# A change to a kernel

A Trainium2 kernel in raw Bass. Each change is traced through the code before it is run; then its result is given, and at the end why.

## The inputs

From the reference program:

~~~python
kernel_name = 'mk_adaln_d1_jaxref_r8_967b26'
~~~

The reference program's inputs, by name, type and shape:

~~~text
L0_attn_x: float32 [1, 2048, 128]
L0_attn_w_qkv: float32 [384, 128]
L0_attn_w_gated: float32 [128, 128]
L0_attn_w_proj: float32 [128, 128]
L0_attn_gn_weight: float32 [128]
L0_attn_gn_bias: float32 [128]
L0_ffn_weight_q: int8 [128, 128]
L0_ffn_weight_scale: float32 [128]
L0_ffn_bias: float32 [128]
L0_c: float32 [1, 128]
L0_wmod: float32 [128, 768]
~~~

## The kernel

This version passes the check below. Parts that the changes do not touch are left out, as marked.

~~~python
from contextlib import ExitStack
import numpy as np
import concourse.bass as bass
from concourse import mybir
F32 = mybir.dt.float32
BF16 = mybir.dt.bfloat16
I32 = mybir.dt.int32
ALU = mybir.AluOpType
ACT = mybir.ActivationFunctionType
AX = mybir.AxisListType
P = 128
T = 2048
C = 128
H, D = 16, 8
L = 32
NJ = P // L
NG = H // NJ
TILES = T // P
GT = 2
GROUPS = TILES // GT
# ... lines 21 to 33 stand in the diff
    _n += _w
CONSTS = _n
# ... lines 36 to 67 stand in the diff
def build(nc, x, wqkv, wgate, wproj, gnw, gnb, wq8, wscale, fbias, cvec, wmod, consts, out):
    with ExitStack() as ctx:
        def sb(name, shape, dt=F32):
            return ctx.enter_context(nc.sbuf_tensor(name, shape, dt))
        def sem(name):
            return ctx.enter_context(nc.semaphore(name))
        X = sb("X", [P, TILES, C])
        K = sb("K", [P, CONSTS])
        Wqkv = sb("Wqkv", [C, 3 * C])
        Wg = sb("Wg", [C, C])
# ... lines 78 to 83 left out
        const = {k: K[:, a:b] for k, (a, b) in AT.items()}
# ... lines 85 to 103 left out
        st1 = sb("st1", [P, TILES, 6])
        mv1 = sb("mv1", [P, TILES, 2])
        ve1 = sb("ve1", [P, TILES])
        rs1 = sb("rs1", [P, TILES])
        XN = sb("XN", [P, 2, GT, C])
        HT = sb("HT", [C, GROUPS, GW])
        SG = sb("SG", [C, T])
        T1 = sb("T1", [P, 2, 2 * C])
# ... lines 112 to 125 stand in the diff
        gmv = sb("gmv", [C, 2])
        ghead = sb("ghead", [C, 2])
        nmw = sb("nmw", [C, 1])
        WpW = sb("WpW", [C, C])
        WpB = sb("WpB", [C, C])
        WpN = sb("WpN", [C, C])
        WA = sb("WA", [C, C])
# ... lines 133 to 138 left out
        st2 = sb("st2", [P, TILES, 6])
        mv2 = sb("mv2", [P, TILES, 2])
        ve2 = sb("ve2", [P, TILES])
        rs2 = sb("rs2", [P, TILES])
        nb2 = sb("nb2", [P, TILES])
# ... lines 144 to 146 left out
        am = sb("am", [P, TILES])
        xs = sb("xs", [P, TILES])
        rx = sb("rx", [P, TILES])
        U = sb("U", [P, 2, GT, C])
        rbias = sb("rbias", [P, 2])
        XQ = sb("XQ", [C, 2, GW], BF16)
# ... lines 153 to 155 left out
        pH = bank("pH")
        pQ = [bank("pQ0"), bank("pQ1")]
        pR = bank("pR")
        pK = bank("pK")
        pA = [bank("pA0"), bank("pA1")]
        pY = bank("pY")
        pP = [pA[0], pA[1], pY, pH]
        pU = [pR, pK]
        pF = [pQ[0], pQ[1]]
        pT = [pA[0], pA[1]]
        pL = [pY, pH]
        x_loaded = [sem(f"x_loaded{g}") for g in range(GROUPS)]
        consts_loaded = sem("consts_loaded")
        ident_loaded = sem("ident_loaded")
        mod_loaded = sem("mod_loaded")
        mod_rows_loaded = sem("mod_rows_loaded")
        weights_loaded = sem("weights_loaded")
        out_weights_loaded = sem("out_weights_loaded")
        qg_zeroed, vb_zeroed, vx_zeroed = sem("qg_zeroed"), sem("vb_zeroed"), sem("vx_zeroed")
        silu_ready, silu_rows = sem("silu_ready"), sem("silu_rows")
        mod_psum, mcol_ready, mrow_ready = sem("mod_psum"), sem("mcol_ready"), sem("mrow_ready")
# ... lines 177 to 192 stand in the diff
        gate_ready, prep_step, gated_y = sem("gate_ready"), sem("prep_step"), sem("gated_y")
        wa_ready, wb_ready = sem("wa_ready"), sem("wb_ready")
        proj_psum, x2_ready = sem("proj_psum"), sem("x2_ready")
        xb_ready = sem("xb_ready")
        ln2_stats, ln2_mv, ln2_ve, ln2_rstd = sem("ln2_stats"), sem("ln2_mv"), sem("ln2_ve"), sem("ln2_rstd")
        nb2_ready = sem("nb2_ready")
        z_ready, zc_ready, h2_ready = sem("z_ready"), sem("zc_ready"), sem("h2_ready")
        amax_ready, xs_ready, rx_ready = sem("amax_ready"), sem("xs_ready"), sem("rx_ready")
        u_ready, u_psum, xq_ready = sem("u_ready"), sem("u_psum"), sem("xq_ready")
        ffn_psum, out_ready = sem("ffn_psum"), sem("out_ready")
        out_stored = [sem(f"out_stored{b}") for b in range(4)]
        last_stored = sem("last_stored")
# ... lines 205 to 208 left out
        def _(sp):
            def load_x(g):
                sp.dma_start(X[:, GT * g:GT * g + GT, :], x_tiles[:, GT * g:GT * g + GT, :]).then_inc(x_loaded[g], 16)
            load_x(0)
            sp.dma_start(Cc[:], cvec).then_inc(mod_loaded, 16)
            sp.dma_start(Wmod[:, 0:2 * C], wmod[:, 0:2 * C]).then_inc(mod_loaded, 16)
            sp.dma_start(K[:, 0:P], consts[:, 0:P]).then_inc(ident_loaded, 16)
            sp.dma_start(Wqkv[:], wqkv).then_inc(weights_loaded, 16)
            load_x(1)
            sp.dma_start(K[:, P:CONSTS], consts[:, P:CONSTS]).then_inc(consts_loaded, 16)
            sp.dma_start(Wg[:], wgate).then_inc(weights_loaded, 16)
            load_x(2)
            sp.dma_start(Wmod[:, 2 * C:6 * C], wmod[:, 2 * C:6 * C]).then_inc(mod_rows_loaded, 16)
            for g in range(3, GROUPS):
                load_x(g)
            sp.dma_start(Wp[:], wproj).then_inc(out_weights_loaded, 16)
            sp.dma_start(W8[:], wq8).then_inc(out_weights_loaded, 16)
            sp.dma_start(Gn[:, 0:1], gnw).then_inc(out_weights_loaded, 16)
# ... lines 227 to 243 stand in the diff
            for i in range(GT):
                n = GT * (GROUPS - 1) + i
                sp.wait_ge(out_ready, n + 1)
                sp.dma_start(out_tiles[:, n, :], OUT[:, (GROUPS - 1) % 4, i, :]).then_inc(last_stored, 16)
            for b in range(4):
                sp.wait_ge(out_stored[b], 16 * ((GROUPS - 2 - b) // 4 + 1))
            sp.wait_ge(last_stored, 16 * GT)
        @block.gpsimd
        def _(pool):
            pool.memset(expo[:], -0.5)
            pool.memset(rbias[:, 0:1], ROUND)
            pool.memset(rbias[:, 1:2], -ROUND)
            pool.memset(VX[:], 0.0).then_inc(vx_zeroed, 1)
            def ln1_root(g):
                t = slice(GT * g, GT * g + GT)
                pool.wait_ge(ln1_mv, GT * (g + 1))
# ... lines 260 to 265 stand in the diff
                pool.tensor_tensor(rs2[:, t], ve2[:, t], expo[:], ALU.pow).then_inc(ln2_rstd, 1)
            def add_rotations(g):
                for i in range(GT):
# ... lines 269 to 275 stand in the diff
                pool.wait_ge(y_ready, g + 1)
                pool.wait_ge(g_ready, g + 1)
                t = slice(GW * g, GW * g + GW)
                pool.tensor_tensor(SGY[:, t], Y[:, t], SG[:, t], ALU.mult).then_inc(gated_y, 1)
            def gated_weights():
                pool.wait_ge(gate_ready, 2)
                pool.tensor_tensor(gscale[:], Frow[:, 0, :], gate[:, 1, :], ALU.mult).then_inc(prep_step, 1)
                pool.tensor_tensor(WpG[:], Wp[:], gate[:, 0, :], ALU.mult).then_inc(prep_step, 1)
                pool.tensor_tensor(gbias[:], Frow[:, 1, :], gate[:, 1, :], ALU.mult).then_inc(gates_ready, 1)
                pool.wait_ge(prep_step, 1)
                pool.tensor_tensor(wf[:], wf0[:], gscale[:], ALU.mult).then_inc(prep_step, 1)
            def normed_weights():
                pool.wait_ge(prep_step, 2)
                pool.tensor_scalar(WpW[:], WpG[:], Gn[:, 0:1], None, ALU.mult).then_inc(gates_ready, 1)
                pool.tensor_scalar(WpB[:], WpG[:], Gn[:, 1:2], None, ALU.mult).then_inc(gates_ready, 1)
            def split_weights(k):
                part, rest, after = [(0, wf, wf1), (1, wf1, wf2), (2, wf2, None)][k]
                pool.wait_ge(prep_step, 3 + 2 * k)
                ins = pool.tensor_copy(wpart[:, part, :], rest[:])
                if after is None:
                    ins.then_inc(gates_ready, 1)
                else:
                    ins.then_inc(prep_step, 1)
                    pool.wait_ge(prep_step, 4 + 2 * k)
                    pool.tensor_tensor(after[:], rest[:], wpart[:, part, :], ALU.subtract).then_inc(prep_step, 1)
            pool.memset(QG[:, 0], 0.0)
            ln1_root(0)
            ln1_root(1)
# ... lines 304 to 312 stand in the diff
                    add_rotations(g + 2)
                if g + 4 < GROUPS:
                    ln1_root(g + 4)
                if g == 3:
# ... lines 317 to 323 left out
            for g in range(EARLY, GROUPS):
                gate_y(g)
            def add_bias(g):
                if g >= 6:
                    pool.wait_ge(out_ready, GT * (g - 5))
                pool.tensor_tensor(XB[:, g % 6], X2[:, g % 6], gbias[:, None, :].to_broadcast([P, GT, C]),
                                   ALU.add).then_inc(xb_ready, 1)
            def add_shift(g):
# ... lines 332 to 334 left out
                pool.tensor_tensor(H2[:, g % 3], ZC[:, g % 2], mrow[:, 1:2, :].to_broadcast([P, GT, C]), ALU.add)\
# ... lines 336 to 350 left out
        def _(act):
            act.wait_ge(mod_loaded, 32)
            act.activation(silu_c[:], Cc[:], ACT.Silu).then_inc(silu_ready, 1)
            def norm_in(g):
                act.wait_ge(mcol_ready, 2)
                act.wait_ge(ht_psum, g + 1)
                act.activation(HT[:, g, :], pH[:, 0:GW], ACT.Identity, bias=mcol[:, 0:1], scale=mcol[:, 1:2])\
# ... lines 358 to 364 stand in the diff
                act.activation(SG[:, t:t + 2 * GW], pQ[k][:], ACT.Silu).then_inc(g_ready, 2)
            def spread_k(g):
                act.wait_ge(consts_loaded, 16)
                act.wait_ge(kt_psum, g + 1)
# ... lines 369 to 416 stand in the diff
                act.wait_ge(proj_psum, g + 1)
                if g >= 6:
                    act.wait_ge(xb_ready, g - 5)
                    act.wait_ge(zc_ready, g - 5)
                act.copy(X2[:, g % 6], pP[g % 4][:, 0:GW].rearrange("p (i c) -> p i c", i=GT)).then_inc(x2_ready, 1)
            def normed_x(g):
# ... lines 423 to 425 left out
                for i in range(GT):
                    n = GT * g + i
                    act.activation(Z[:, g % 2, i, :], X2[:, g % 6, i, :], ACT.Identity, bias=nb2[:, n:n + 1],
                                   scale=rs2[:, n:n + 1]).then_inc(z_ready, 1)
            def quantize(g):
# ... lines 431 to 434 left out
                for i in range(GT):
                    n = GT * g + i
                    act.activation(U[:, b, i, :], H2[:, g % 3, i, :], ACT.Identity, bias=rbias[:, 0:1],
                                   scale=rx[:, n:n + 1]).then_inc(u_ready, 1)
# ... lines 439 to 442 left out
            def unbias(g):
# ... lines 444 to 447 left out
                act.activation(XQ[:, b, :], pU[b][:, 0:GW], ACT.Identity, bias=rbias[:, 1:2]).then_inc(xq_ready, 1)
# ... lines 449 to 451 left out
            act.activation(WA[:], WpW[:], ACT.Copy, scale=grs[:]).then_inc(wa_ready, 1)
# ... lines 453 to 475 left out
        def _(dve):
            def ln1(g):
                dve.wait_ge(x_loaded[g], 16)
                for i in range(GT):
                    n = GT * g + i
                    dve.bn_stats(st1[:, n, :], X[:, n, :]).then_inc(ln1_stats, 1)
                for i in range(GT):
                    n = GT * g + i
                    dve.wait_ge(ln1_stats, n + 1)
# ... lines 485 to 555 stand in the diff
            def gates(k):
                raw = mrow[:, ::3, :]
                if k == 0:
                    dve.wait_ge(mrow_ready, 1)
                    dve.scalar_tensor_tensor(gate_abs[:], raw, -1.0, raw, ALU.mult, ALU.max).then_inc(mod_step, 1)
                    dve.tensor_scalar(gate_sgn[:], raw, 0.0, 2.0, ALU.is_ge, ALU.mult).then_inc(mod_step, 1)
                elif k == 1:
                    dve.tensor_scalar(cb1[:], mrow[:, 2, :], 1.0, None, ALU.add)
                    dve.wait_ge(mod_step, 4)
                    dve.tensor_scalar(gate_big[:], gate_abs[:], 0.25, None, ALU.max).then_inc(mod_step, 1)
                else:
                    dve.wait_ge(mod_step, 5)
                    dve.scalar_tensor_tensor(gate[:], gate_sgn[:], -1.0, gate_big[:], ALU.add, ALU.mult)\
                        .then_inc(gate_ready, 1)
                    dve.wait_ge(out_weights_loaded, 16 * 6)
# ... lines 571 to 576 stand in the diff
            dve.tensor_copy(mcol[:, 0:1], pA[0][:, 0:1]).then_inc(mcol_ready, 1)
            dve.tensor_scalar(mcol[:, 1:2], pA[0][:, 1:2], 1.0, None, ALU.add).then_inc(mcol_ready, 1)
            ln1(1)
            dve.wait_ge(silu_ready, 1)
# ... lines 581 to 629 stand in the diff
            dve.wait_ge(gn_step, 1)
            dve.scalar_tensor_tensor(gmv[:, 1:2], gmv[:, 0:1], gmv[:, 0:1], gmv[:, 1:2], ALU.mult, ALU.add)\
                .then_inc(gn_step, 1)
            dve.wait_ge(gn_psum, 1)
            dve.tensor_copy(ghead[:], pR[:, 0:2]).then_inc(gn_step, 1)
            dve.wait_ge(gn_step, 3)
            dve.tensor_scalar(gsq[:], ghead[:, 0:1], ghead[:, 0:1], LN_EPS, ALU.mult, ALU.subtract)\
                .then_inc(gn_step, 1)
            dve.tensor_tensor(nmw[:], ghead[:, 0:1], Gn[:, 0:1], ALU.mult).then_inc(gn_step, 1)
            dve.wait_ge(gn_step, 4)
            dve.scalar_tensor_tensor(gve[:], ghead[:, 1:2], -1.0, gsq[:], ALU.mult, ALU.subtract).then_inc(gn_ve, 1)
            dve.wait_ge(gn_step, 5)
            dve.wait_ge(gates_ready, 3)
            dve.tensor_scalar(WpN[:], WpG[:], nmw[:], None, ALU.mult).then_inc(gn_step, 1)
            dve.wait_ge(gn_step, 6)
            dve.wait_ge(gn_rstd, 1)
            dve.scalar_tensor_tensor(WB[:], WpN[:], grs[:], WpB[:], ALU.mult, ALU.add).then_inc(wb_ready, 1)
            def shift(g):
                t = slice(GT * g, GT * g + GT)
                dve.wait_ge(ln2_rstd, g + 1)
                dve.scalar_tensor_tensor(nb2[:, t], mv2[:, t, 0], -1.0, rs2[:, t], ALU.mult, ALU.mult)\
# ... lines 651 to 659 left out
            def variance(g):
                t = slice(GT * g, GT * g + GT)
                dve.wait_ge(ln2_mv, GT * (g + 1))
                dve.tensor_scalar(ve2[:, t], mv2[:, t, 1], LN_EPS, None, ALU.add).then_inc(ln2_ve, 1)
            def modulate(g):
# ... lines 665 to 667 left out
                dve.tensor_tensor(ZC[:, g % 2], Z[:, g % 2], cb1[:, None, :].to_broadcast([P, GT, C]), ALU.mult)\
                    .then_inc(zc_ready, 1)
            def finish(g, i):
# ... lines 671 to 675 left out
                dve.scalar_tensor_tensor(OUT[:, g % 4, i, :], pF[b][:, P * i:P * i + P], xs[:, n:n + 1],
                                         XB[:, g % 6, i, :], ALU.mult, ALU.add).then_inc(out_ready, 1)
# ... lines 678 to 682 left out
            def scale(g):
# ... lines 684 to 713 left out
            scale(last - 2)
# ... lines 715 to 718 left out
            scale(last - 1)
            inverse(last - 1)
            absmax(last)
            scale(last)
# ... lines 723 to 728 left out
            for i in range(GT):
# ... lines 730 to 733 left out
                dve.scalar_tensor_tensor(OUT[:, last % 4, i, :], pL[i][:, 0:P], xs[:, n:n + 1],
                                         XB[:, last % 6, i, :], ALU.mult, ALU.add).then_inc(out_ready, 1)
        @block.tensor
        def _(pe):
            ident = const["ident"]
            def keep_warm(n):
                for _ in range(n):
                    pe.matmul(pA[1][:, 0:P], warm[:], warm[:], start=True, stop=True)
            pe.wait_ge(warm_zeroed, 1)
            keep_warm(9)
            pe.wait_ge(mod_loaded, 32)
            pe.wait_ge(silu_ready, 1)
            pe.matmul(pA[0][:, 0:1], Wmod[:, 0:C], silu_c[:], start=True, stop=True)
# ... lines 747 to 757 stand in the diff
            def project_qkv(g, i):
                n = GT * g + i
                pe.wait_ge(weights_loaded, 32)
# ... lines 761 to 778 stand in the diff
                pe.matmul(pQ[k][:, GW * half:GW * half + GW], Wg[:], HT[:, g, :], start=True, stop=True)\
# ... lines 780 to 810 stand in the diff
                    pe.wait_ge(a_ready, n - 1)
                for m in range(NJ):
                    t = slice(P * i + L * m, P * i + L * m + L)
                    ins = pe.matmul(pA[n % 2][:, P * m:P * m + P],
                                    KX[:, b, NJ * i + m, :, :].rearrange("p j s -> p (j s)"), QG[:, b, :, t],
                                    start=True, stop=True)
                ins.then_inc(a_psum, 1)
            def times_v(g, i):
                b, n = g % 2, GT * g + i
                pe.wait_ge(a_ready, n + 1)
# ... lines 821 to 836 stand in the diff
            transpose_x(0)
            keep_warm(2)
            for i in range(GT):
                project_qkv(0, i)
            transpose_x(1)
# ... lines 842 to 884 stand in the diff
                b = g % 4
                if g == 2:
                    pe.wait_ge(y_ready, GROUPS)
                if g == 3:
                    pe.wait_ge(ht_ready, GROUPS)
                if g >= 4:
                    pe.wait_ge(x2_ready, g - 3)
                pe.matmul(pP[b][:, 0:GW], ident, X[:, GT * g:GT * g + GT, :].rearrange("p i c -> p (i c)"),
                          start=True, stop=False, skip_group_check=True)
            def project_out(g):
                b = g % 4
                pe.wait_ge(gated_y, g + 1)
                for i in range(GT):
                    t = slice(GW * g + P * i, GW * g + P * i + P)
                    dst = pP[b][:, P * i:P * i + P]
                    pe.matmul(dst, SG[:, t], WB[:], start=False, stop=False, skip_group_check=True)
                    ins = pe.matmul(dst, SGY[:, t], WA[:], start=False, stop=True, skip_group_check=True)
                ins.then_inc(proj_psum, 1)
            def transpose_u(g):
# ... lines 904 to 907 left out
                for i in range(GT):
                    ins = pe.transpose(pU[b][:, P * i:P * i + P], U[:, b, i, :], ident)
                ins.then_inc(u_psum, 1)
            def feed_forward(g):
# ... lines 912 to 915 left out
                for i in range(GT):
                    for w in range(3):
                        ins = pe.matmul(pF[b][:, P * i:P * i + P], XQ[:, b, P * i:P * i + P], wpart[:, w, :],
                                        start=(w == 0), stop=(w == 2))
                ins.then_inc(ffn_psum, 1)
            residual(3)
            late_gate(EARLY)
# ... lines 923 to 925 left out
            pe.matmul(pR[:, 0:2], const["heads"], gmv[:], start=True, stop=True).then_inc(gn_psum, 1)
# ... lines 927 to 950 left out
            def feed_forward_tile(i):
                pe.wait_ge(xq_ready, GROUPS - 1 + i + 1)
                for w in range(3):
                    ins = pe.matmul(pL[i][:, 0:P], XQ[:, (GROUPS - 1) % 2, P * i:P * i + P], wpart[:, w, :],
# ... lines 955 to 961 left out
def kernel(**inputs):
# ... lines 963 to 966 left out
    rows = np.concatenate([order, C + order, 2 * C + np.arange(C)])
# ... lines 968 to 988 left out
~~~

## The check

Each version is built for the chip and then run in the instruction-level simulator with its race detector on. The run must end, and the outputs must be finite and agree with the reference within bounds. A version can fail by a data race, a semaphore race, a deadlock, NaN or inf, wrong values, a read of memory that it has not written, or a refusal by the build. The simulator fills memory that was never written with NaN and refuses most reads of bytes that still belong to an earlier tile.

## Change 1, to the kernel above

~~~diff
--- before.py
+++ after.py
@@ -21,13 +21,12 @@
 GW = GT * P
 NC = GW // L
 EARLY = 4
-SLOTS = NC + 1
+BLOCKS = NJ + 1
 LN_EPS = 1e-5
 Q_EPS = 1e-6
 Q_MAX = 127.0
 ROUND = 12582912.0
-WIDTHS = dict(ident=P, ropec=TILES * 2 * D, ropes=TILES * 2 * D, mask=P, qdec=L, vdec=H, jmask=NJ, kmask=L,
-              decay=SLOTS, heads=P)
+WIDTHS = dict(ident=P, ropec=2 * C, ropes=2 * C, carry=P, mask=L, kmask=L, jmask=NJ, heads=P)
 AT, _n = {}, 0
 for _k, _w in WIDTHS.items():
     AT[_k] = (_n, _n + _w)
@@ -36,32 +35,32 @@
 def constants():
     gamma = 1.0 - 2.0 ** (-5.0 - np.arange(H))
     half = np.arange(0, D, 2, dtype=np.float32)
-    inv_freq = (np.float32(1.0) / np.float32(10000.0) ** (half / np.float32(D))).astype(np.float32)
-    t = np.arange(T, dtype=np.float32)
-    angle = (t[:, None] * inv_freq[None, :]).astype(np.float32).astype(np.float64)
-    scale = ((half + 0.4 * D) / (1.4 * D))[None, :].astype(np.float64) ** ((t - T // 2) / 512.0)[:, None]
-    cos, sin = np.cos(angle), np.sin(angle)
+    freq = (np.float32(1.0) / np.float32(10000.0) ** (half / np.float32(D))).astype(np.float64)
+    step = ((half + 0.4 * D) / (1.4 * D)).astype(np.float64) ** (1.0 / 512.0)
+    growth = gamma[:, None] * step[None, :]
+    p = np.arange(P)
+    def frame(fn, sign):
+        return fn(p[:, None] * freq[None, :])[:, None, :] * growth[None] ** (sign * p[:, None, None])
     def table(first, second):
-        return np.concatenate([first, second], axis=1)
-    ropec = np.stack([table(cos * scale, cos * scale), table(cos / scale, cos / scale)], axis=1)
-    ropes = np.stack([table(-sin * scale, sin * scale), table(-sin / scale, sin / scale)], axis=1)
-    by_tile = lambda a: a.reshape(TILES, P, 2 * D).transpose(1, 0, 2).reshape(P, TILES * 2 * D)
-    p = np.arange(P)
-    pos = np.arange(L)
+        return np.stack([first, second], axis=2).reshape(P, C)
+    cq, sq, ck, sk = frame(np.cos, 1.0), frame(np.sin, 1.0), frame(np.cos, -1.0), frame(np.sin, -1.0)
+    scale = D ** -0.5
+    carry = np.zeros((H, 2, D // 2, H, 2, D // 2))
+    for h in range(H):
+        for i in range(D // 2):
+            cos, sin, by = np.cos(P * freq[i]), np.sin(P * freq[i]), growth[h, i] ** P
+            carry[h, 0, i, h, 0, i] = carry[h, 1, i, h, 1, i] = by * cos
+            carry[h, 1, i, h, 0, i] = by * sin
+            carry[h, 0, i, h, 1, i] = -by * sin
     head_of = p // D
-    j, s = p // L, p % L
-    head = NJ * np.arange(NG)[None, :] + j[:, None]
-    mask = (pos[None, None, :] >= s[:, None, None]) * gamma[head][:, :, None] ** (-float(L)) * D ** -0.5
     c = {
         "ident": np.eye(P),
-        "ropec": by_tile(ropec),
-        "ropes": by_tile(ropes),
-        "mask": mask.reshape(P, P),
-        "qdec": gamma[head_of][:, None] ** pos[None, :],
-        "vdec": gamma[None, :] ** (L - p % L)[:, None],
+        "ropec": np.concatenate([scale * table(cq, cq), table(ck, ck)], axis=1),
+        "ropes": np.concatenate([scale * table(-sq, sq), table(-sk, sk)], axis=1),
+        "carry": carry.reshape(P, P),
+        "mask": np.arange(L)[None, :] >= (p % L)[:, None],
+        "kmask": (head_of % NJ)[:, None] == (np.arange(L) // D)[None, :],
         "jmask": (head_of % NJ)[:, None] == np.arange(NJ)[None, :],
-        "kmask": ((head_of % NJ)[:, None] == (pos // D)[None, :]) * D ** -0.5,
-        "decay": np.where(np.arange(SLOTS)[None, :] == 0, 0.0, gamma[head_of][:, None] ** float(L)),
         "heads": (head_of[:, None] == head_of[None, :]) / -float(D),
     }
     return np.concatenate([np.asarray(c[k], np.float32) for k in WIDTHS], axis=1)
@@ -112,14 +111,13 @@
         T2 = sb("T2", [P, 2, 2 * C])
         QK = sb("QK", [P, 2, GT, 2 * C])
         VD = sb("VD", [P, 2, GT, C])
+        QT = sb("QT", [C, 2, GW])
         QG = sb("QG", [C, 2, NG, GW])
         KX = sb("KX", [C, 2, NC, NJ, L])
-        VX = sb("VX", [P, 2, NC, NG, L])
-        VB = sb("VB", [P, 2, GT, NJ, C])
+        VX = sb("VX", [P, 2, NC * NG, NJ, D])
+        VB = sb("VB", [P, 2, NJ, GT, C])
         AM = sb("AM", [P, 3, NJ * P])
-        KV = sb("KV", [C, 2, L, SLOTS])
-        SC = sb("SC", [C, 2, L, SLOTS])
-        DEC = sb("DEC", [C, L, SLOTS])
+        SC = sb("SC", [C, 4, BLOCKS, L])
         Y = sb("Y", [C, T])
         SGY = sb("SGY", [C, T])
         gst = sb("gst", [C, GROUPS, 6])
@@ -177,16 +175,18 @@
         mod_step = sem("mod_step")
         gates_ready = sem("gates_ready")
         ln1_stats, ln1_mv, ln1_ve, ln1_rstd = sem("ln1_stats"), sem("ln1_mv"), sem("ln1_ve"), sem("ln1_rstd")
+        xn_first = sem("xn_first")
         xn_ready, ht_psum, ht_ready = sem("xn_ready"), sem("ht_psum"), sem("ht_ready")
         qkv_psum = sem("qkv_psum")
         g_psum, g_ready = sem("g_psum"), sem("g_ready")
         rope_parts, qk_ready, vd_ready = sem("rope_parts"), sem("qk_ready"), sem("vd_ready")
         qt_psum, kt_psum, kx_ready = sem("qt_psum"), sem("kt_psum"), sem("kx_ready")
-        qg_first, qg_ready = sem("qg_first"), sem("qg_ready")
+        qt_ready, qg_loaded = sem("qt_ready"), [sem("qg_loaded0"), sem("qg_loaded1")]
         warm_zeroed = sem("warm_zeroed")
         vb_loaded = [sem("vb_loaded0"), sem("vb_loaded1")]
-        vx_ready = sem("vx_ready")
-        kv_psum, kv_ready, states_ready = sem("kv_psum"), sem("kv_ready"), sem("states_ready")
+        vj_psum, vx_ready = sem("vj_psum"), sem("vx_ready")
+        states_zeroed = sem("states_zeroed")
+        kv_psum, states_ready = sem("kv_psum"), sem("states_ready")
         a_psum, a_ready, y_partial = sem("a_psum"), sem("a_ready"), sem("y_partial")
         y_psum, y_ready, gn_stats = sem("y_psum"), sem("y_ready"), sem("gn_stats")
         gn_step, gn_psum, gn_ve, gn_rstd = sem("gn_step"), sem("gn_psum"), sem("gn_ve"), sem("gn_rstd")
@@ -227,17 +227,32 @@
             sp.dma_start(Gn[:, 1:2], gnb).then_inc(out_weights_loaded, 16)
             sp.dma_start(Frow[:, 0, :], wscale.partition_broadcast(P)).then_inc(out_weights_loaded, 16)
             sp.dma_start(Frow[:, 1, :], fbias.partition_broadcast(P)).then_inc(out_weights_loaded, 16)
-            def spread_v(g):
+            def prefix_v(g):
                 b = g % 2
                 sp.wait_ge(vd_ready, GT * (g + 1))
                 if g >= 2:
-                    sp.wait_ge(kv_psum, g - 1)
+                    sp.wait_ge(kv_psum, GT * (g - 1))
                 for m in range(NJ):
                     rows = slice(L * m, L * m + L)
-                    sp.dma_start(VB[rows, b, :, m, :], VD[rows, b, :, :]).then_inc(vb_loaded[b], 16)
+                    sp.dma_start(VB[rows, b, m:NJ].rearrange("p k i c -> p k (i c)"),
+                                 VD[rows, b].rearrange("p i c -> p (i c)")[:, None, :].to_broadcast([L, NJ - m, GW]))\
+                        .then_inc(vb_loaded[b], 16)
+            def spread_q(g):
+                b = g % 2
+                sp.wait_ge(qt_ready, g + 1)
+                if g == 0:
+                    sp.wait_ge(qg_zeroed, 1)
+                if g >= 2:
+                    sp.wait_ge(y_psum, g - 1)
+                for q in range(NG):
+                    rows = slice(L * q, L * q + L)
+                    sp.dma_start(QG[rows, b, q, :], QT[rows, b, :]).then_inc(qg_loaded[b], 16)
+            spread_q(0)
             sp.wait_ge(vb_zeroed, 1)
-            for g in range(GROUPS):
-                spread_v(g)
+            prefix_v(0)
+            for g in range(1, GROUPS):
+                spread_q(g)
+                prefix_v(g)
             for g in range(GROUPS - 1):
                 sp.wait_ge(out_ready, GT * (g + 1))
                 sp.dma_start(out_tiles[:, GT * g:GT * g + GT, :], OUT[:, g % 4, :, :]).then_inc(out_stored[g % 4], 16)
@@ -260,6 +275,13 @@
                 pool.tensor_scalar(ve1[:, t], mv1[:, t, 1], LN_EPS, None, ALU.add).then_inc(ln1_ve, 1)
                 pool.wait_ge(ln1_ve, g + 1)
                 pool.tensor_tensor(rs1[:, t], ve1[:, t], expo[:], ALU.pow).then_inc(ln1_rstd, 1)
+            def center(g):
+                pool.wait_ge(ln1_rstd, g + 1)
+                pool.wait_ge(ht_psum, g - 1)
+                for i in range(GT):
+                    n = GT * g + i
+                    pool.tensor_scalar(XN[:, g % 2, i, :], X[:, n, :], mv1[:, n, 0:1], rs1[:, n:n + 1],
+                                       ALU.subtract, ALU.mult).then_inc(xn_ready, 1)
             def ln2_root(g):
                 t = slice(GT * g, GT * g + GT)
                 pool.wait_ge(ln2_ve, g + 1)
@@ -269,7 +291,7 @@
                     n = GT * g + i
                     pool.wait_ge(rope_parts, 2 * (n + 1))
                     if g >= 2:
-                        pool.wait_ge(kv_psum, g - 1)
+                        pool.wait_ge(kv_psum, GT * (g - 1))
                     pool.tensor_tensor(QK[:, g % 2, i, :], T1[:, n % 2, :], T2[:, n % 2, :], ALU.add)\
                         .then_inc(qk_ready, 1)
             def gate_y(g):
@@ -304,9 +326,12 @@
             pool.memset(QG[:, 1], 0.0).then_inc(qg_zeroed, 1)
             add_rotations(0)
             ln1_root(2)
+            center(2)
             add_rotations(1)
             ln1_root(3)
             for g in range(GROUPS):
+                if g + 3 < GROUPS:
+                    center(g + 3)
                 if 1 <= g <= EARLY:
                     gate_y(g - 1)
                 if g + 2 < GROUPS:
@@ -358,7 +383,7 @@
                     .then_inc(ht_ready, 1)
             def gate_in(g):
                 act.wait_ge(g_psum, g + 1)
-                act.activation(SG[:, GW * g:GW * g + GW], pH[:, GW:2 * GW], ACT.Silu).then_inc(g_ready, 1)
+                act.activation(SG[:, GW * g:GW * g + GW], pY[:, GW:2 * GW], ACT.Silu).then_inc(g_ready, 1)
             def late_gates_in(k):
                 act.wait_ge(g_psum, EARLY + 2 * (k + 1))
                 t = GW * (EARLY + 2 * k)
@@ -369,48 +394,48 @@
                 if g >= 2:
                     act.wait_ge(a_psum, GT * (g - 1))
                 for j in range(NJ):
-                    act.activation(KX[:, g % 2, :, j, :], pK[:, 0:GW].rearrange("p (n t) -> p n t", t=L), ACT.Copy,
+                    act.activation(KX[:, g % 2, :, j, :], pK[:, GW:2 * GW].rearrange("p (n t) -> p n t", t=L), ACT.Copy,
                                    scale=const["jmask"][:, j:j + 1])\
                         .then_inc(kx_ready, 1)
-            def spread_v(g, chunks=range(NJ)):
+            def spread_v(g):
                 b = g % 2
-                act.wait_ge(vx_zeroed, 1)
-                act.wait_ge(vd_ready, GT * (g + 1))
-                if g >= 2:
-                    act.wait_ge(y_psum, g - 1)
-                src = VD[:, b].rearrange("p i (q c) -> p i q c", q=NG)
-                for m in chunks:
-                    for j in range(NJ):
-                        act.copy(VX[L * j:L * j + L, b, m::NJ, :, D * j:D * j + D],
-                                 src[L * m:L * m + L, :, :, D * j:D * j + D]).then_inc(vx_ready, 1)
-            def spread_q(g):
-                act.wait_ge(qg_zeroed, 1)
+                act.wait_ge(vj_psum, g + 1)
+                if g == 0:
+                    act.wait_ge(vx_zeroed, 1)
+                if g >= 2:
+                    act.wait_ge(y_partial, GT * (g - 1))
+                for j in range(NJ):
+                    rows = slice(L * j, L * j + L)
+                    act.copy(VX[rows, b, :, j, :], pH[rows, GW:2 * GW].rearrange("p (k e) -> p k e", e=D))\
+                        .then_inc(vx_ready, 1)
+            def keep_q(g):
                 act.wait_ge(qt_psum, g + 1)
                 if g >= 2:
-                    act.wait_ge(y_psum, g - 1)
-                for q in range(NG):
-                    rows = slice(L * q, L * q + L)
-                    act.copy(QG[rows, g % 2, q, :], pR[rows, 0:GW]).then_inc(qg_ready, 1)
+                    act.wait_ge(qg_loaded[g % 2], 16 * NG * (g // 2))
+                act.copy(QT[:, g % 2, :], pK[:, 0:GW]).then_inc(qt_ready, 1)
+            def keep_y(g):
+                act.wait_ge(y_psum, g + 1)
+                act.copy(Y[:, GW * g:GW * g + GW], pY[:, 0:GW]).then_inc(y_ready, 1)
             norm_in(0)
             norm_in(1)
-            spread_v(0, range(NJ // 2))
+            spread_v(0)
+            keep_q(0)
             spread_k(0)
-            gate_in(0)
-            spread_v(0, range(NJ // 2, NJ))
-            gate_in(1)
-            spread_q(1)
+            keep_q(1)
             norm_in(2)
             spread_k(1)
             spread_v(1)
-            gate_in(2)
+            keep_y(0)
+            gate_in(0)
             norm_in(3)
             for g in range(1, GROUPS):
                 if g + 1 < GROUPS:
-                    spread_q(g + 1)
+                    keep_q(g + 1)
                     spread_k(g + 1)
                     spread_v(g + 1)
-                if g + 2 < EARLY:
-                    gate_in(g + 2)
+                keep_y(g)
+                if g < EARLY:
+                    gate_in(g)
                 if g + 3 < GROUPS:
                     norm_in(g + 3)
             def keep_x2(g):
@@ -485,71 +510,41 @@
                     dve.bn_aggr(mv1[:, n, :], st1[:, n, :]).then_inc(ln1_mv, 1)
             def ln1_apply(g):
                 dve.wait_ge(ln1_rstd, g + 1)
-                if g >= 2:
-                    dve.wait_ge(ht_psum, g - 1)
                 for i in range(GT):
                     n = GT * g + i
                     dve.tensor_scalar(XN[:, g % 2, i, :], X[:, n, :], mv1[:, n, 0:1], rs1[:, n:n + 1],
-                                      ALU.subtract, ALU.mult).then_inc(xn_ready, 1)
-            ropec = const["ropec"].rearrange("p (n a d) -> p n a d", n=TILES, a=2)
-            ropes = const["ropes"].rearrange("p (n a r i) -> p n a r i", n=TILES, a=2, r=2)
+                                      ALU.subtract, ALU.mult).then_inc(xn_first, 1)
             def rope(g, i):
-                b = g % 2
                 dve.wait_ge(consts_loaded, 16)
                 n = GT * g + i
                 ps = pQ[n % 2]
                 dve.wait_ge(qkv_psum, n + 1)
                 if n >= 2:
                     dve.wait_ge(qk_ready, n - 1)
-                dve.tensor_tensor(T1[:, n % 2, :].rearrange("p (a h d) -> p a h d", a=2, h=H),
-                                  ps[:, 0:2 * C].rearrange("p (a h d) -> p a h d", a=2, h=H),
-                                  ropec[:, n, :, None, :].to_broadcast([P, 2, H, D]), ALU.mult)\
-                    .then_inc(rope_parts, 1)
-                for a in range(2):
-                    src = ps[:, C * a:C * a + C].rearrange("p (h r i) -> p h r i", h=H, r=2)
-                    ins = dve.tensor_tensor(
-                        T2[:, n % 2, C * a:C * a + C].rearrange("p (h r i) -> p h r i", h=H, r=2),
-                        src[:, :, ::-1, :], ropes[:, n, a, None, :, :].to_broadcast([P, H, 2, D // 2]), ALU.mult)
-                ins.then_inc(rope_parts, 1)
-            def decay_v(g, i):
+                dve.tensor_tensor(T1[:, n % 2, :], ps[:, 0:2 * C], const["ropec"], ALU.mult).then_inc(rope_parts, 1)
+                by_half = lambda u: u.rearrange("p (h r i) -> p h r i", r=2, i=D // 2)
+                dve.tensor_tensor(by_half(T2[:, n % 2, :]), by_half(ps[:, 0:2 * C])[:, :, ::-1, :],
+                                  by_half(const["ropes"]), ALU.mult).then_inc(rope_parts, 1)
+            def keep_v(g, i):
                 b, n = g % 2, GT * g + i
-                ps = pQ[n % 2]
                 if i == 0 and g >= 2:
                     dve.wait_ge(vb_loaded[b], 16 * NJ * (g // 2))
-                    dve.wait_ge(vx_ready, NJ * NJ * (g - 1))
-                dve.tensor_tensor(VD[:, b, i, :].rearrange("p (h d) -> p h d", h=H),
-                                  ps[:, 2 * C:3 * C].rearrange("p (h d) -> p h d", h=H),
-                                  const["vdec"][:, :, None].to_broadcast([P, H, D]), ALU.mult)\
-                    .then_inc(vd_ready, 1)
-            def decay_y(g):
-                dve.wait_ge(y_psum, g + 1)
-                dve.tensor_tensor(Y[:, GW * g:GW * g + GW].rearrange("p (n t) -> p n t", t=L),
-                                  pY[:, 0:GW].rearrange("p (n t) -> p n t", t=L),
-                                  const["qdec"][:, None, :].to_broadcast([C, NC, L]), ALU.mult).then_inc(y_ready, 1)
-            def states(g):
-                b = g % 2
-                if g >= 2:
-                    dve.wait_ge(y_psum, g - 1)
-                if g == 0:
-                    dve.memset(KV[:, 0, :, 0:1], 0.0).then_inc(kv_ready, 1)
-                else:
-                    dve.wait_ge(states_ready, g)
-                    dve.tensor_copy(KV[:, b, :, 0], SC[:, 1 - b, :, NC]).then_inc(kv_ready, 1)
-                dve.wait_ge(kv_psum, g + 1)
-                dve.tensor_tensor(KV[:, b, :, 1:SLOTS].rearrange("p e n -> p n e"),
-                                  pR[:, GW:2 * GW].rearrange("p (n e) -> p n e", e=L),
-                                  const["kmask"][:, None, :].to_broadcast([C, NC, L]), ALU.mult).then_inc(kv_ready, 1)
-                dve.wait_ge(kv_ready, 2 * (g + 1))
-                dve.tensor_tensor_scan(SC[:, b].rearrange("p e n -> p (e n)"), DEC[:].rearrange("p e n -> p (e n)"),
-                                       KV[:, b].rearrange("p e n -> p (e n)"), 0.0, ALU.mult, ALU.add)\
+                dve.tensor_copy(VD[:, b, i, :], pQ[n % 2][:, 2 * C:3 * C]).then_inc(vd_ready, 1)
+            def states(n):
+                dve.wait_ge(kv_psum, n + 1)
+                if n >= 4:
+                    dve.wait_ge(y_psum, n // GT - 1)
+                dve.tensor_tensor(SC[:, n % 4], pR[:, 0:BLOCKS * L].rearrange("p (k e) -> p k e", e=L),
+                                  const["kmask"][:, None, :].to_broadcast([C, BLOCKS, L]), ALU.mult)\
                     .then_inc(states_ready, 1)
             def mask_scores(n):
                 dve.wait_ge(a_psum, n + 1)
                 if n >= 3:
                     dve.wait_ge(y_partial, n - 2)
-                dve.tensor_tensor(AM[:, n % 3, :].rearrange("p (m t) -> p m t", m=NJ),
-                                  pA[n % 2][:].rearrange("p (m t) -> p m t", m=NJ),
-                                  const["mask"][:, None, :].to_broadcast([P, NJ, P]), ALU.mult).then_inc(a_ready, 1)
+                dve.tensor_tensor(AM[:, n % 3, :].rearrange("p (m t) -> p m t", t=L),
+                                  pA[n % 2][:].rearrange("p (m t) -> p m t", t=L),
+                                  const["mask"][:, None, :].to_broadcast([P, NJ * NG, L]), ALU.mult)\
+                    .then_inc(a_ready, 1)
             def group_stats(g):
                 dve.wait_ge(y_ready, g + 1)
                 dve.bn_stats(gst[:, g, :], Y[:, GW * g:GW * g + GW]).then_inc(gn_stats, 1)
@@ -571,6 +566,7 @@
                     dve.tensor_copy(wf0[:], W8[:]).then_inc(gate_ready, 1)
             dve.memset(warm[:], 0.0).then_inc(warm_zeroed, 1)
             dve.memset(VB[:], 0.0).then_inc(vb_zeroed, 1)
+            dve.memset(SC[:, 3, :, :], 0.0).then_inc(states_zeroed, 1)
             ln1(0)
             ln1_apply(0)
             dve.wait_ge(mod_psum, 1)
@@ -581,49 +577,35 @@
             dve.memset(silu_b[:], 1.0).then_inc(mod_step, 1)
             dve.wait_ge(mod_step, 1)
             dve.tensor_scalar(silu_b[:], silu_b[:], silu_c[:], None, ALU.mult).then_inc(silu_rows, 1)
-            dve.wait_ge(consts_loaded, 16)
-            dve.tensor_copy(DEC[:], const["decay"][:, None, :].to_broadcast([C, L, SLOTS])).then_inc(mod_step, 1)
             ln1_apply(1)
             for i in range(GT):
                 rope(0, i)
-            for i in range(GT):
-                decay_v(0, i)
+                keep_v(0, i)
             ln1(2)
-            dve.wait_ge(qt_psum, 1)
-            dve.wait_ge(qg_zeroed, 1)
-            for q in range(NG):
-                rows = slice(L * q, L * q + L)
-                dve.tensor_copy(QG[rows, 0, q, :], pR[rows, 0:GW]).then_inc(qg_first, 1)
             for i in range(GT):
                 rope(1, i)
-                decay_v(1, i)
-            ln1_apply(2)
+                keep_v(1, i)
             ln1(3)
             mask_scores(0)
             dve.wait_ge(mod_psum, 2)
             dve.tensor_copy(mrow[:], pY[:].rearrange("p (a c) -> p a c", a=4)).then_inc(mrow_ready, 1)
-            mask_scores(1)
-            dve.wait_ge(mod_step, 2)
-            states(0)
             for g in range(GROUPS):
                 if g >= 1:
                     mask_scores(GT * g)
                     group_stats(g - 1)
-                    mask_scores(GT * g + 1)
-                if g + 3 < GROUPS:
-                    ln1_apply(g + 3)
+                mask_scores(GT * g + 1)
+                states(GT * g)
                 if g + 2 < GROUPS:
                     rope(g + 2, 0)
-                    decay_v(g + 2, 0)
+                    keep_v(g + 2, 0)
+                states(GT * g + 1)
+                if g + 2 < GROUPS:
                     rope(g + 2, 1)
-                    decay_v(g + 2, 1)
-                if g + 1 < GROUPS:
-                    states(g + 1)
+                    keep_v(g + 2, 1)
                 if g + 4 < GROUPS:
                     ln1(g + 4)
                 if g < 3:
                     gates(g)
-                decay_y(g)
             group_stats(GROUPS - 1)
             dve.wait_ge(gn_stats, GROUPS)
             dve.bn_aggr(gmv[:], gst[:].rearrange("p g s -> p (g s)")).then_inc(gn_step, 1)
@@ -747,11 +729,14 @@
             pe.matmul(pA[0][:, 1:2], Wmod[:, C:2 * C], silu_c[:], start=True, stop=True).then_inc(mod_psum, 1)
             def transpose_x(g):
                 pe.wait_ge(ident_loaded, 16)
-                pe.wait_ge(xn_ready, GT * (g + 1))
+                if g < 2:
+                    pe.wait_ge(xn_first, GT * (g + 1))
+                else:
+                    pe.wait_ge(xn_ready, GT * (g - 1))
                 if g >= 1:
                     pe.wait_ge(ht_ready, g)
                 if g >= 2:
-                    pe.wait_ge(g_ready, min(g, EARLY))
+                    pe.wait_ge(vx_ready, NJ * (g - 1))
                 for i in range(GT):
                     ins = pe.transpose(pH[:, P * i:P * i + P], XN[:, g % 2, i, :], ident)
                 ins.then_inc(ht_psum, 1)
@@ -761,18 +746,23 @@
                 pe.wait_ge(ht_ready, g + 1)
                 if n >= 2:
                     pe.wait_ge(vd_ready, n - 1)
-                pe.matmul(pQ[n % 2][:, 0:3 * C], HT[:, g, P * i:P * i + P], Wqkv[:], start=True, stop=True)\
+                tokens = HT[:, g, P * i:P * i + P]
+                pe.matmul(pQ[n % 2][:, 0:2 * C], tokens, Wqkv[:, 0:2 * C], start=True, stop=True)
+                pe.matmul(pQ[n % 2][:, 2 * C:3 * C], tokens, Wqkv[:, 2 * C:3 * C], start=True, stop=True)\
                     .then_inc(qkv_psum, 1)
-            def q_spread(g):
-                if g == 0:
-                    pe.wait_ge(qg_first, NG)
-                else:
-                    pe.wait_ge(qg_ready, NG * g)
-            def project_gate(g):
+            def project_heads_v(g):
                 pe.wait_ge(ht_ready, max(g + 1, 2))
                 if g >= 1:
-                    pe.wait_ge(g_ready, g)
-                pe.matmul(pH[:, GW:2 * GW], Wg[:], HT[:, g, :], start=True, stop=True).then_inc(g_psum, 1)
+                    pe.wait_ge(vx_ready, NJ * g)
+                values = Wqkv[:, 2 * C:3 * C].rearrange("c (q j e) -> c j q e", q=NG, j=NJ)
+                for k in range(NC):
+                    for j in range(NJ):
+                        ins = pe.matmul(pH[L * j:L * j + L, GW + L * k:GW + L * k + L], HT[:, g, L * k:L * k + L],
+                                        values[:, j], start=True, stop=True, skip_group_check=True)
+                ins.then_inc(vj_psum, 1)
+            def project_gate(g):
+                pe.wait_ge(weights_loaded, 32)
+                pe.matmul(pY[:, GW:2 * GW], Wg[:], HT[:, g, :], start=True, stop=True).then_inc(g_psum, 1)
             def late_gate(g):
                 k, half = (g - EARLY) // 2, (g - EARLY) % 2
                 pe.wait_ge(vd_ready, TILES)
@@ -780,31 +770,30 @@
                     .then_inc(g_psum, 1)
             def transpose_qk(g):
                 b = g % 2
-                if g == 1:
-                    pe.wait_ge(qg_first, NG)
-                if g >= 2:
-                    pe.wait_ge(kv_ready, 2 * g)
                 if g >= 1:
+                    pe.wait_ge(qt_ready, g)
                     pe.wait_ge(kx_ready, NJ * g)
                 for i in range(GT):
                     pe.wait_ge(qk_ready, GT * g + i + 1)
-                    ins = pe.transpose(pR[:, P * i:P * i + P], QK[:, b, i, 0:C], ident)
+                    ins = pe.transpose(pK[:, P * i:P * i + P], QK[:, b, i, 0:C], ident)
                 ins.then_inc(qt_psum, 1)
                 for i in range(GT):
-                    ins = pe.transpose(pK[:, P * i:P * i + P], QK[:, b, i, C:2 * C], ident)
+                    ins = pe.transpose(pK[:, GW + P * i:GW + P * i + P], QK[:, b, i, C:2 * C], ident)
                 ins.then_inc(kt_psum, 1)
-            def chunk_states(g):
-                b = g % 2
+            def chunk_states(g, i):
+                b, n = g % 2, GT * g + i
                 pe.wait_ge(vb_loaded[b], 16 * NJ * (g // 2 + 1))
-                q_spread(max(g, 1))
-                if g >= 1:
-                    pe.wait_ge(kv_ready, 2 * g)
-                for i in range(GT):
-                    for q in range(NG):
-                        ch = slice(L * q, L * q + L)
-                        ins = pe.matmul(pR[ch, GW + P * i:GW + P * i + P], QK[:, b, i, C + L * q:C + L * q + L],
-                                        VB[:, b, i, :, ch], start=True, stop=True)
-                ins.then_inc(kv_psum, 1)
+                if n == 0:
+                    pe.wait_ge(states_zeroed, 1)
+                else:
+                    pe.wait_ge(states_ready, n)
+                for q in range(NG):
+                    ch = slice(L * q, L * q + L)
+                    pe.matmul(pR[ch, L:BLOCKS * L], QK[:, b, i, C + L * q:C + L * q + L], VB[:, b, :, i, ch],
+                              start=True, stop=False, skip_group_check=True)
+                pe.matmul(pR[:, 0:BLOCKS * L], const["carry"],
+                          SC[:, (n - 1) % 4, NJ:BLOCKS, :].to_broadcast([C, BLOCKS, L]),
+                          start=False, stop=True, skip_group_check=True).then_inc(kv_psum, 1)
             def scores(g, i):
                 b, n = g % 2, GT * g + i
                 if n >= 2:
@@ -821,16 +810,19 @@
                 for m in range(NJ):
                     k = NJ * i + m
                     for q in range(NG):
-                        ins = pe.matmul(pY[L * q:L * q + L, L * k:L * k + L], VX[:, b, k, q, :],
+                        ins = pe.matmul(pY[L * q:L * q + L, L * k:L * k + L],
+                                        VX[:, b, NG * k + q].rearrange("p j e -> p (j e)"),
                                         AM[:, n % 3, P * m + L * q:P * m + L * q + L],
                                         start=(k == 0), stop=False, skip_group_check=True)
                 ins.then_inc(y_partial, 1)
             def times_states(g, i):
                 b = g % 2
-                pe.wait_ge(states_ready, g + 1)
-                for k in range(NJ * i, NJ * i + NJ):
+                n = GT * g + i
+                pe.wait_ge(states_ready, n + 1)
+                for m in range(NJ):
+                    k = NJ * i + m
                     for q in range(NG):
-                        ins = pe.matmul(pY[L * q:L * q + L, L * k:L * k + L], SC[:, b, :, k],
+                        ins = pe.matmul(pY[L * q:L * q + L, L * k:L * k + L], SC[:, n % 4, m, :],
                                         QG[:, b, q, L * k:L * k + L], start=False, stop=True, skip_group_check=True)
                 if i == GT - 1:
                     ins.then_inc(y_psum, 1)
@@ -842,43 +834,41 @@
             pe.wait_ge(mod_rows_loaded, 16)
             pe.wait_ge(silu_rows, 1)
             pe.matmul(pY[:], silu_b[:], Wmod[:, 2 * C:6 * C], start=True, stop=True).then_inc(mod_psum, 1)
+            project_heads_v(0)
             transpose_qk(0)
-            project_qkv(1, 0)
-            project_gate(0)
-            project_qkv(1, 1)
+            for i in range(GT):
+                project_qkv(1, i)
             pe.wait_ge(mcol_ready, 2)
             for g in range(GROUPS):
-                q_spread(g)
+                b = g % 2
+                pe.wait_ge(qg_loaded[b], 16 * NG * (g // 2 + 1))
                 pe.wait_ge(kx_ready, NJ * (g + 1))
                 scores(g, 0)
+                if g + 1 < GROUPS:
+                    transpose_qk(g + 1)
                 if g == 0:
-                    project_gate(1)
-                    transpose_qk(1)
                     transpose_x(2)
-                    scores(g, 1)
-                    chunk_states(0)
+                scores(g, 1)
+                if g + 1 < GROUPS:
+                    project_heads_v(g + 1)
+                chunk_states(g, 0)
+                if g == 0:
                     pe.wait_ge(mrow_ready, 1)
                 else:
-                    if g + 1 < GROUPS:
-                        transpose_qk(g + 1)
-                    scores(g, 1)
                     pe.wait_ge(y_ready, g)
-                pe.wait_ge(vx_ready, NJ * NJ * (g + 1))
+                    pe.wait_ge(g_ready, min(g, EARLY))
+                pe.wait_ge(vx_ready, NJ * (g + 1))
                 times_v(g, 0)
                 if g + 2 < GROUPS:
                     project_qkv(g + 2, 0)
-                else:
-                    times_states(g, 0)
+                chunk_states(g, 1)
                 times_v(g, 1)
                 if g + 2 < GROUPS:
                     project_qkv(g + 2, 1)
-                if g + 1 < GROUPS:
-                    chunk_states(g + 1)
-                if g + 2 < EARLY:
-                    project_gate(g + 2)
-                if g + 2 < GROUPS:
-                    times_states(g, 0)
+                times_states(g, 0)
                 times_states(g, 1)
+                if g < EARLY:
+                    project_gate(g)
                 if g + 3 < GROUPS:
                     transpose_x(g + 3)
             def residual(g):
~~~

### Trace

1. Hunks in order.
 - Constants: `SLOTS` becomes `BLOCKS` = 5; tables are rebuilt relative to the tile, and a `carry` matrix appears.
 - Buffers: `QT` is new, `VX`, `VB` and `SC` are reshaped, `KV` and `DEC` are gone.
 - Semaphores: `xn_first`, `qt_ready`, `qg_loaded`, `vj_psum` and `states_zeroed` are new.
 - SP: `prefix_v` and `spread_q` DMAs.
 - Pool: `center` fills `XN`, and the `kv_psum` counts change.
 - ACT: `gate_in` reads `pY[:, GW:]`; `spread_k` reads `pK[:, GW:]`; `spread_v` reads `pH[:, GW:]`; `keep_q` reads `pK[:, 0:GW]`; `keep_y` reads `pY[:, 0:GW]`.
 - DVE: one-step `rope`, `keep_v`, `states(n)` per tile, a new mask shape, zeroing of `SC[:, 3]`.
 - PE: `project_heads_v`, both transposes of `transpose_qk` into `pK`, prefix `chunk_states` in `pR`, gates in `pY`, a new main loop.

2. Is the carried state correct? Advancing q by 128 positions gives q0' = q0 cos − q1 sin and q1' = q1 cos + q0 sin, times growth^128. Hence S0' = cos S0 + sin S1 and S1' = cos S1 − sin S0. `carry[h, 1, i, h, 0, i] = by * sin` and `carry[h, 0, i, h, 1, i] = -by * sin` match with carry as the stationary operand. The factor `D ** -0.5` sits once, in the q tables. Smallest growth is about 0.966, so growth^−127 is about 77, harmless in fp32. The math agrees.

3. Do the flags in `chunk_states` work? Four matmuls write `pR[ch, L:BLOCKS * L]`, columns 32..159, one quadrant each, with start=True. The carry matmul covers columns 0..159 with start=False. Columns 0..31 had their bits cleared, so it overwrites; the others accumulate. The Trainium skill's PSUM page states exactly this clearing of a whole bank by quadrant. For n = 0 the operand is slot (−1)%4 = 3, zeroed under `states_zeroed`. Slot 3 is next written at n = 3. Sound.

4. Are prefixes and `VX` filled correctly? `VB[rows, b, m:NJ]` puts chunk m in entries k ≥ m, so output block k+1 sums chunks 0..k, and block m serves query chunk m. Rows with k < m stay zero from the memset, before `vb_zeroed`. `pH[rows, GW:2*GW]` is 256 columns = 32 (k q) × 8; `VX[rows, b, :, j, :]` is 32×32×8. Shapes agree. `vx_zeroed` precedes the first copy.

5. Deadlock over the first trips? PE reaches `scores(0,0)` after `qg_loaded[0]` = 64, fed by `keep_q(0)` and `spread_q(0)`. `transpose_x(2)` needs `xn_ready` 2 from `center(2)`, whose `ht_psum` wait is 1. `chunk_states(0,1)` needs `states_ready` 1; DVE first does `mask_scores(0)`, the mrow copy and `mask_scores(1)`, with a_psum 2 already issued by PE. `transpose_x(3)` needs `vx_ready` 8, from `spread_v(1)` after `project_heads_v(1)`. A middle trip, g = 2: `states(4)` needs `y_psum` 1, long past. No cycle appears.

6. Are the DMA counts exact? `vb_loaded[b]` rises 64 per group and is waited at `16*NJ*(g//2+1)`. `qg_loaded[b]` likewise, and `keep_q` of g ≥ 2 waits for it before rewriting `QT`, so the next DMAs of that parity cannot start early. This closes.

7. Is `pH` safe as one bank with two halves? `project_heads_v(1)` in trip g = 0 waits `ht_ready` max(2,2) = 2 and `vx_ready` 4, then writes `pH[:, GW:2*GW]`. Before it PE issued `transpose_x(2)`, which raises `ht_psum` to 3 and releases `norm_in(2)`, ACT reading `pH[:, 0:GW]`. Does any wait put `norm_in(2)` before the write? That would take `ht_ready` 3. In between stands only `scores(0,1)`, whose n is 1 and so has no `a_ready` wait. On ACT, `norm_in(2)` follows `keep_q(1)`; PE waits for nothing after that. ACT read and PE write of one bank, across all quadrants, are unordered. In a middle trip g = 3, `project_heads_v(4)` waits `ht_ready` 5, while `norm_in(5)` needs the value 6 to be past. Same gap.

8. Is it the same with `pK`? `transpose_qk` attaches `qt_psum` to the last q transpose into `pK[:, 0:GW]`, then immediately writes `pK[:, GW + P * i:...]`. `keep_q(g)` waits for `qt_psum` g+1 and reads `pK[:, 0:GW]`. Nothing orders that read with the k transposes, already for g = 0. Before the change q used `pR` and k used `pK`, separate banks.

9. And `pY`? `times_states(g,1)` raises `y_psum`, releasing `keep_y(g)` to read `pY[:, 0:GW]`; the next PE instruction for g < 4 is `project_gate(g)`, waiting only `weights_loaded`, and it writes `pY[:, GW:2*GW]`. Again one bank, unordered.

10. Do disjoint columns excuse this? The PSUM page says that a TensorE write against a ScalarE read in the same bank and quadrant collides even at disjoint columns. The removed code respected it: `chunk_states` waited `q_spread(max(g, 1))`, which protected no address it touched, only the read of `pR`'s other half. The new `transpose_x` still waits `vx_ready` for the same purpose; the opposite direction lacks its wait.

11. Other places: `rope` operands have three free dims; `center` takes SBUF operands on Pool; `QK` reuse waits `kv_psum` 2(g−1), which covers both tiles; `AM` reuse is guarded by `y_partial`. Removed buffers outweigh the 2 KiB of `QT`. These hold.

12. Weighing: values, counts and progress look right. Three bank overlaps lack an order on every schedule, first at `transpose_qk(0)` against `keep_q(0)`. The expected first failure is a PSUM bank conflict reported as a data race.

Verdict before the run: it fails with a data race (chance of passing: 13 in 100).

### Result

The version failed with a data race.

~~~text
PsumBankConflict: PSUM bank conflict (core 0): Activation READ(pK) and the earlier PE WRITE(pK) both use PSUM bank 4, partitions 0-31, and nothing orders them: the earlier instruction is PE instruction #58 and engine Activation is only synchronized with PE instructions through #56.
Prior Instruction I-1273 :  PE Matmult out=[dt.float32@pK_set+384:[[512, 128], [1, 128]]] in=[dt.float32@K_set:[[964, 128], [1, 128]], dt.float32@QK_set+384:[[1024, 128], [1, 128]]] start_tensor_calc=True stop_tensor_calc=True is_transpose=True tile_size=(128, 128) tile_position=(0, 0)  update:S[kt_psum]++1
Current Instruction I-407 : ACT TensorCopy wait:S[qt_psum]>=1 out=[dt.float32@QT_set:[[512, 128], [1, 256]]] in=[dt.float32@pK_set:[[512, 128], [1, 256]]]  update:S[qt_ready]++1
~~~

## Trying a fix

Step 8 found it: the `pK` write at column offset 384, updating `kt_psum`, is unordered with `keep_q(0)`'s `qt_psum` read in bank 4. The read needs `kt_psum`; steps 7 and 9 need `norm_in` before `project_heads_v`, and `project_gate` before `keep_y`.

~~~diff
--- before.py
+++ after.py
@@ -410,5 +410,5 @@
                         .then_inc(vx_ready, 1)
             def keep_q(g):
-                act.wait_ge(qt_psum, g + 1)
+                act.wait_ge(kt_psum, g + 1)
                 if g >= 2:
                     act.wait_ge(qg_loaded[g % 2], 16 * NG * (g // 2))
@@ -416,4 +416,5 @@
             def keep_y(g):
                 act.wait_ge(y_psum, g + 1)
+                act.wait_ge(g_psum, min(g + 1, EARLY))
                 act.copy(Y[:, GW * g:GW * g + GW], pY[:, 0:GW]).then_inc(y_ready, 1)
             norm_in(0)
@@ -752,5 +753,5 @@
                     .then_inc(qkv_psum, 1)
             def project_heads_v(g):
-                pe.wait_ge(ht_ready, max(g + 1, 2))
+                pe.wait_ge(ht_ready, min(g + 2, GROUPS))
                 if g >= 1:
                     pe.wait_ge(vx_ready, NJ * g)
~~~

Each ACT read then follows the last PE write into its bank, and each next PE write follows the read. `project_heads_v(g + 1)` needs `norm_in(g + 2)`, whose transposes and preceding ACT work PE has already issued. `project_gate(g)` waits for nothing from `keep_y(g)`, and the k transposes wait for nothing from `keep_q(g)`, so no cycle appears. The counts stop at `GROUPS` and `EARLY`. A fault in the left-out tail, or wrong values hidden by the early stop, remains the risk. Chance of passing: 80 in 100.

The patched version deadlocked.

~~~text
DeadlockException: Deadlock detected!
simulate(): machine quiescent with 41 timeline(s) still parked — deadlock:
  Core 0: DVE waits for an instruction of its own.
  Core 0: DVE is stuck at I-817 (TensorScalarPtr, kernel.py:561): mod_step (Sem122) is 3 and must be >= 4. DVE I-817 (Tens
~~~

### A second try, on top of the first

The bank conflict no longer shows; a deadlock behind it does. The visible part of the cut message has `mod_step` at 3 where DVE needs 4. On the printed lines the `silu_b` memset raises it once and `gates(0)` twice, for `gate_abs` and `gate_sgn`: 3. The fourth increment came from the `DEC` copy, whose removal by change 1 set this off; `gates(1)` still waits for 4 before it can issue `gate_big`, the only later increment. That then makes 4, so the wait for 5 in `gates(2)` would stall next. Both counts must fall by one. Restoring an increment for a deleted buffer would only pad the count; lowered waits still cover the inputs of each step.

~~~diff
--- before.py
+++ after.py
@@ -558,8 +558,8 @@
                 elif k == 1:
                     dve.tensor_scalar(cb1[:], mrow[:, 2, :], 1.0, None, ALU.add)
-                    dve.wait_ge(mod_step, 4)
+                    dve.wait_ge(mod_step, 3)
                     dve.tensor_scalar(gate_big[:], gate_abs[:], 0.25, None, ALU.max).then_inc(mod_step, 1)
                 else:
-                    dve.wait_ge(mod_step, 5)
+                    dve.wait_ge(mod_step, 4)
                     dve.scalar_tensor_tensor(gate[:], gate_sgn[:], -1.0, gate_big[:], ALU.add, ALU.mult)\
                         .then_inc(gate_ready, 1)
~~~

`gates(1)` passes at 3, after `gate_abs` and `gate_sgn`, and `gates(2)` at 4, after `gate_big`. No printed wait on `mod_step` asks for more. Walking the trips further, `ht_ready` reaches 8 before `project_heads_v(6)` and `project_heads_v(7)`, and the `states` and `vb_loaded` waits look earlier in order. The remaining risks are a fault in later trips or the partly unprinted tail, and the rebuilt tables' values, which neither run compared. Those weigh less than the exact count found here. Chance of passing: 82 in 100.

The patched version passed the check.

The run confirms the lowered counts, and with them that the new bank orders let the kernel end with agreeing values; it was not run on a chip. The two patches together cure both faults. The first gives up three overlaps: the q copy with the k transposes, `keep_y` with `project_gate`, and `norm_in` with `project_heads_v`. The `pH` and `pY` hunks were not tested alone. No printed wait reads `qt_psum` any more, so its increment could go.

## Why change 1 failed

The deciding rule comes from the Trainium skill's PSUM page: two engines on one bank and quadrant need an order, whatever the columns. The kernel before the change kept q in `pR` and k in `pK`. For the second fault the rule is that a wait for at least a count passes only if enough increments can come before it; the `DEC` copy supplied one of them before the change.

The first fault can give a wrong run on a chip: the page gives `PSUM_COLLISION` and wrong data for a TensorE write overlapping a ScalarE read. That was not run here.

The trace in hindsight. The forecast was right. Step 8 decided it, naming the reported pair, and step 10 gave the rule.

Step 12 is false in "values, counts and progress look right": the values held, but the counts and the progress did not. Step 5 followed the waits of the first trips and left out `gates(1)`, which runs in the trip g = 1 and stalls without any cycle between engines. The race came first and hid it; the first try's run showed it.

The overlaps of steps 7 and 9 were not reported; the patched version orders them with `ht_ready` `min(g + 2, GROUPS)` and with `g_psum` in `keep_y`.

To carry over. When a rewrite puts two PE outputs into halves of one PSUM bank, check that each read of one half by another engine is ordered, in one direction or the other, against each write of the other half in the same quadrant. When a block is deleted, recount every later wait on the semaphore it incremented.
